# A change to a kernel

A Trainium2 kernel in raw Bass. Each change is traced through the code before it is run; then its result is given, and at the end why.

## The inputs

The reference program's inputs, by name, type and shape:

~~~text
L0_attn_x: float32 [16, 256, 128]
L0_attn_Wq: float32 [128, 128]
L0_attn_Wk: float32 [128, 128]
L0_attn_Wv: float32 [128, 128]
L0_ffn_ln1_w: float32 [128]
L0_ffn_ln1_b: float32 [128]
L0_ffn_ln2_w: float32 [128]
L0_ffn_ln2_b: float32 [128]
L0_ffn_w_qkv: float32 [128, 384]
L0_ffn_b_qkv: float32 [384]
L0_ffn_w_o: float32 [128, 128]
L0_ffn_b_o: float32 [128]
L0_ffn_w_gate: float32 [128, 8]
L0_ffn_w1: float32 [8, 128, 512]
L0_ffn_b1: float32 [8, 512]
L0_ffn_w2: float32 [8, 512, 128]
L0_ffn_b2: float32 [8, 128]
L1_attn_P_q: float32 [16, 128, 64]
L1_attn_P_k: float32 [16, 128, 64]
L1_attn_P_v: float32 [16, 128, 64]
L1_attn_P_o: float32 [16, 128, 64]
L1_ffn_gate_w: float32 [16, 128]
L1_ffn_w1: float32 [16, 128, 256]
L1_ffn_w2: float32 [16, 256, 128]
~~~

## The kernel

This version passes the check below. Parts that the changes do not touch are left out, as marked.

~~~python
from contextlib import ExitStack
import concourse.bass as bass
from concourse import mybir
F32 = mybir.dt.float32
F32R = mybir.dt.float32r
BF16 = mybir.dt.bfloat16
I32 = mybir.dt.int32
U32 = mybir.dt.uint32
ALU = mybir.AluOpType
ACT = mybir.ActivationFunctionType
AX = mybir.AxisListType
ds = bass.ds
P = 128
# ... lines 14 to 18 left out
x_first x_loaded w_loaded p_loaded moe_w_loaded ident_zero ident_ready consts_made zero_ready tables_zeroed dve_step
stats_taken spread_ready root_ready xn_ready yn_ready hb_ready
w_turned w_turned_copied pq_turned pq_copied pk_turned pk_copied a_made a_copied po_turned po_copied b1_turned b1_copied
xt_turned xt_copied qkv_done qk_split v_copied
s_ready s_reduced m_turned m_copied st_ready exp_done pv_done ct_copied ct_turned rec_done o_ready
ot_turned ot_copied wo_done h_added x_added rows_init
rt_turned rt_copied rt_logits rt_kept odds_ready sums_ready sums_kept slots_ready weights_ready
scattered x_in0 x_in1 up_in0 up_in1 down_in0 down_in1 e_turned e_copied e_half e_hidden e_gelu e_out e_added e_stored0 e_stored1
combined base_added
u_ready u_copied s0_ready s1_ready max0_ready max1_ready exp0_done exp1_done diag_masked diag_summed
share_ready v1_ready o1_ready o1_turned o1_copied y_ready y_added out_sent
""".split()
def build(nc, A, out):
    B, S, D = A["L0_attn_x"].shape
    NT = B * S // P
    QT = S // P
    HEADS = 16
    HD = D // HEADS
    GROUPS = 4
    UNITS = 8
    SCALE = 1.0 / float(HD) ** 0.5
    JOBS = 2 * B
    DK = A["L1_attn_P_q"].shape[2]
    DV = A["L1_attn_P_v"].shape[2]
    E0, _, F0 = A["L0_ffn_w1"].shape
    E1, _, F1 = A["L1_ffn_w1"].shape
    TOP = 2
    SLOTS = 256
    STEPS0 = NT * P * TOP // SLOTS + E0
    CAP = int(1.25 * NT * P * TOP / E1)
    CT = CAP // P
# ... lines 50 to 58 stand in the diff
            return into.enter_context(nc.sbuf_tensor(name, shape, dt))
        s = {n: ctx.enter_context(nc.semaphore(n)) for n in SEMAPHORES}
        rows_sent = [ctx.enter_context(nc.semaphore(f"rows_sent{j}")) for j in range(4)]
        m_sent = [ctx.enter_context(nc.semaphore(f"m_sent{j}")) for j in range(4)]
        xs_staged = [ctx.enter_context(nc.semaphore(f"xs_staged{j}")) for j in range(4)]
        x_in, up_in, down_in = ([s[f"{n}{p}"] for p in range(2)] for n in ("x_in", "up_in", "down_in"))
        e_stored = [s["e_stored0"], s["e_stored1"]]
        gathered = [ctx.enter_context(nc.semaphore(f"gathered{k}")) for k in range(8)]
        xg = [nc.dram_tensor("xg0", (ROWS0, D), F32).ap(), nc.dram_tensor("xg1", (ROWS1 + NT * P * TOP, D), F32).ap()]
        yg = [nc.dram_tensor("yg0", (ROWS0, D), F32).ap(), nc.dram_tensor("yg1", (ROWS1, D), F32).ap()]
        X = sb("X", [P, NT, D])
        XN = sb("XN", [P, NT, D])
        YN = sb("YN", [P, NT, D])
        HB = sb("HB", [P, NT, D])
        stats = sb("stats", [P, NT, 6])
        st = sb("st", [P, 6, NT])
        ident = sb("ident", [P, P])
        identb = sb("identb", [P, P], BF16)
        ones = sb("ones", [P, P])
        before = sb("before", [P, P])
        tri0 = sb("tri0", [P, 4, P], BF16)
        tri1 = sb("tri1", [P, 2, 2 * P], BF16)
        wo = sb("wo", [P, D])
        lnw = sb("lnw", [P, 4])
        bqk = sb("bqk", [P, 2])
        bv = sb("bv", [P, D])
        bo = sb("bo", [P, D])
        wqkv = [sb(f"wqkv{a}", [P, 3, D]) for a in range(2)]
        b1T = sb("b1T", [P, E0 * F0 // P])
        b2all = sb("b2all", [P, E0, D])
        wg = [sb("wg0", [P, E0]), sb("wg1", [P, E1])]
        AH = sb("AH", [P, HEADS, D])
        PoT = sb("PoT", [P, HEADS // 2, D])
        Pv = sb("Pv", [P, HEADS * DV])
        xs = [sb(f"xs{a}", [P, QT, D]) for a in range(2)]
        xT = [sb(f"xT{a}", [P, S]) for a in range(2)]
        revi = sb("revi", [P, E1], I32)
        rev = sb("rev", [P, E1])
        stepi = sb("stepi", [P, STEPS0], I32)
        stepf = sb("stepf", [P, STEPS0])
        dumpi = sb("dumpi", [P, NT, TOP], I32)
        dump = sb("dump", [P, NT, TOP])
        capi = sb("capi", [P, E1], I32)
        capb = sb("capb", [P, E1])
        top = sb("top", [P, TOP, NT])
        tj = sb("tj", [P, TOP, NT])
        tw = sb("tw", [P, TOP, NT])
        tmp = sb("tmp", [P, 4, NT])
        slot = sb("slot", [P, TOP, NT])
        slot_to = sb("slot_to", [P, TOP, NT], I32)
        slot_from = sb("slot_from", [P, TOP, NT], I32)
        cnt = sb("cnt", [P, 4, E0])
        cnti = sb("cnti", [P, E0], I32)
        emapf = sb("emapf", [P, STEPS0])
        emap = sb("emap", [P, STEPS0], I32)
        def expert_buffers(into):
            return [dict(x=sb(f"ex{p}", [P, CT, D], F32, into), w1=sb(f"ew1{p}", [P, F0], F32, into),
                         w2=sb(f"ew2{p}", [P, F0 // P, D], F32, into), xT=sb(f"exT{p}", [P, CAP], F32, into),
# ... lines 117 to 123 stand in the diff
        with ExitStack() as early:
            praw = sb("praw", [P, HEADS, DK], F32, early)
            kraw = sb("kraw", [P, HEADS, DK], F32, early)
            oraw = sb("oraw", [P, HEADS, DV], F32, early)
            PqT = sb("PqT", [P, HEADS // 2, D], F32, early)
            PkT = sb("PkT", [P, HEADS // 2, D], F32, early)
        with ExitStack() as routing:
            LG = sb("LG", [P, NT, E1], F32, routing)
            OH = sb("OH", [P, TOP, NT, E1], F32, routing)
            RK = sb("RK", [P, NT, E1], F32, routing)
            TA = sb("TA", [P, NT, E1], F32, routing)
            TB = sb("TB", [P, NT, E1], F32, routing)
            inside = sb("inside", [P, NT, E1], F32, routing)
            total = sb("total", [P, NT, E1], F32, routing)
            rT = [sb(f"rT{p}", [P, 4 * P], F32, routing) for p in range(3)]
        ex = expert_buffers(ctx)
        with ExitStack() as first:
            nat = [sb(f"nat{a}", [P, 4, S], F32R, first) for a in range(2)]
            rows = [sb(f"rows{j}", [P, GROUPS, 2, S], F32R, first) for j in range(4)]
            va = [sb(f"va{j}", [P, QT, HEADS, 32], F32, first) for j in range(4)]
            negm = [sb(f"negm{a}", [P, QT, HEADS], F32, first) for a in range(2)]
            mT = [sb(f"mT{a}", [HEADS, S], F32R, first) for a in range(2)]
            probs = sb("probs", [P, 2, 4, S], F32, first)
            ctxT = sb("ctxT", [P, 4, S], F32, first)
            rec = sb("rec", [P, 2 * HEADS], F32, first)
            o = sb("o", [P, QT, D], F32, first)
            oT = sb("oT", [P, S], F32, first)
        for p in range(2):
            ex[p]["g"] = sb(f"eg{p}", [P, 4, HALF])
        U = [sb(f"U{p}", [P, 4, S]) for p in range(2)]
        EX0 = [sb(f"EX0{p}", [P, 4, P]) for p in range(2)]
        EX1 = [sb(f"EX1{p}", [P, 4, S]) for p in range(2)]
        DG = [sb(f"DG{p}", [P, 2, 4, P]) for p in range(2)]
        nm = [sb(f"nm{p}", [P, 2, 4]) for p in range(2)]
        den = [sb(f"den{p}", [P, QT, HEADS]) for p in range(2)]
        num = [sb(f"num{p}", [P, QT, HEADS]) for p in range(2)]
        share = [sb(f"share{p}", [P, QT, HEADS]) for p in range(2)]
        O1 = sb("O1", [P, HEADS * DV])
        O1T = sb("O1T", [P, HEADS // 2, P])
        ps = ctx.enter_context(nc.psum_tensor("ps", [P, 8, 512], F32))
        ps_s, ps_t, ps_pv, ps_m = ps[:, 0:2, :], ps[:, 2:4, :], ps[:, 4:6, :], ps[:, 6:8, :]
        def flat(ap):
            return ap.rearrange("p a d -> p (a d)")
        block = ctx.enter_context(nc.Block())
        @block.sync
        def _(sp):
            xv = A["L0_attn_x"].rearrange("b (q p) d -> p (b q) d", p=P)
            step = NT // 4
            for i in range(4):
                sp.dma_start(X[:, i * step:(i + 1) * step, :], xv[:, i * step:(i + 1) * step, :]).then_inc(s["x_loaded" if i else "x_first"], 16)
            loads = [(wraw[:, i, :], A[n]) for i, n in enumerate(("L0_attn_Wq", "L0_attn_Wk", "L0_attn_Wv"))]
            loads += [(wqkv[1][:, :, :], A["L0_ffn_w_qkv"].rearrange("d (t e) -> d t e", t=3)), (wo[:, :], A["L0_ffn_w_o"])]
            loads += [(lnw[:, i:i + 1], A[n].rearrange("(d a) -> d a", a=1))
                      for i, n in enumerate(("L0_ffn_ln1_w", "L0_ffn_ln1_b", "L0_ffn_ln2_w", "L0_ffn_ln2_b"))]
            loads += [(bqk[:, t:t + 1], A["L0_ffn_b_qkv"][t * D:(t + 1) * D].rearrange("(e a) -> e a", a=1)) for t in range(2)]
            loads += [(bv[:, :], A["L0_ffn_b_qkv"][2 * D:3 * D].rearrange("(a e) -> a e", a=1).broadcast_to([P, D])),
                      (bo[:, :], A["L0_ffn_b_o"].rearrange("(a e) -> a e", a=1).broadcast_to([P, D])),
                      (b2all[:, :, :], A["L0_ffn_b2"].rearrange("(a e) d -> a e d", a=1).broadcast_to([P, E0, D])),
                      (b1raw[:, :], A["L0_ffn_b1"].rearrange("e (f p) -> (e f) p", p=P)),
                      (wg[0][:, :], A["L0_ffn_w_gate"]), (wg1raw[:, :], A["L1_ffn_gate_w"])]
# ... lines 184 to 194 stand in the diff
                src = (YN, XN)[pas]
                if not isinstance(q, int) or 4 * q + j >= 2:
                    sp.wait_ge(s["xt_turned"], 4 * q + j - 1)
                sp.dma_start(xs[j % 2][:, :, :], src[:, ds(8 * q + 2 * j - 2 * B * pas, 2), :]).then_inc(xs_staged[j], 16)
            def send_rows(q, j):
                q, j = q + j // 4, j % 4
                sp.wait_ge(s["qk_split"], 16 * q + 4 * j + 4)
                for g in range(GROUPS):
                    for role, part, side, m in ((0, 2, 0, 1), (0, 1, 1, 1), (1, 0, 0, 2), (2, 2, 0, 2)):
                        sp.dma_start(rows[j][role:P:4, g, side:side + m, :].bitcast(F32),
                                     nat[j % 2][32 * g:32 * g + 32, part:part + m, :].bitcast(F32)).then_inc(rows_sent[j], 16)
            def send_m(q, j):
                q, j = q + j // 4, j % 4
                sp.wait_ge(s["m_copied"], 4 * q + j + 1)
                for g in range(GROUPS):
                    sp.dma_start(rows[j][31:P:32, g, 0, :].bitcast(F32), mT[j % 2][4 * g:4 * g + 4, :].bitcast(F32)).then_inc(m_sent[j], 16)
            def job(pas, q, j, more=4):
                send_m(q, j + 1)
                if more >= 4:
                    stage(pas, q, j + 4)
                if more >= 3:
                    send_rows(q, j + 3)
            sp.wait_ge(s["yn_ready"], FIRST)
            stage(0, 0, 0)
            stage(0, 0, 1)
            sp.wait_ge(s["rows_init"], 12)
            send_rows(0, 0)
            stage(0, 0, 2)
            send_rows(0, 1)
            stage(0, 0, 3)
# ... lines 225 to 228 left out
            for pas in range(2):
                q0 = half_q * pas
                job(pas, q0, 0)
                with sp.Fori(q0, q0 + half_q - 2) as q:
# ... lines 233 to 239 left out
            sp.wait_ge(s["scattered"], 16 * NT * TOP)
            sp.wait_ge(s["weights_ready"], 1)
            def load_x(i, p):
                sp.dma_start(ex[p]["x"][:, 0:2, :], xg[0][ds(i * SLOTS, SLOTS), :].rearrange("(k p) d -> p k d", p=P)).then_inc(x_in[p], 16)
# ... lines 244 to 274 left out
            with sp.Fori(0, STEPS0 // 2 - 2) as h:
# ... lines 276 to 295 left out
            with sp.Fori(0, BEFORE // 2) as h:
                for p in range(2):
                    stage1(2 * h + p + 2, p)
            sp.wait_ge(s["scattered"], 32 * NT * TOP)
            sp.wait_ge(s["weights_ready"], 2)
            def load_tokens(e, p):
                sp.dma_start(ex[p]["x"][:, :, :], xg[1][ds(e * CAP, CAP), :].rearrange("(k p) d -> p k d", p=P)).then_inc(x_in[p], 16)
# ... lines 303 to 313 left out
            with sp.Fori(0, E1 // 2 - 1) as h:
# ... lines 315 to 324 left out
            with sp.Fori(BEFORE // 2, B // 2 - 1) as h:
# ... lines 326 to 328 left out
            for i in range(4):
                sp.wait_ge(s["combined"], TOP * NT + TOP * step * (i + 1))
# ... lines 331 to 333 left out
        def _(pool):
# ... lines 335 to 341 left out
            pool.memset(zeros[:, :], 0.0).then_inc(s["zero_ready"], 1)
            pool.affine_select(out=before[:, :], in_=before[:, :], compare_op=ALU.is_gt, fill=0.0, base=0,
                               pattern=[[1, P]], channel_multiplier=-1).then_inc(s["consts_made"], 1)
            pool.affine_select(out=tri0[:, :, :], in_=tri0[:, :, :], compare_op=ALU.is_ge, fill=NEVER, base=0,
                               pattern=[[0, 4], [-1, P]], channel_multiplier=1).then_inc(s["consts_made"], 1)
            pool.affine_select(out=tri1[:, :, :], in_=tri1[:, :, :], compare_op=ALU.is_ge, fill=NEVER, base=P,
                               pattern=[[0, 2], [-1, 2 * P]], channel_multiplier=1).then_inc(s["consts_made"], 1)
            pool.memset(ones[:, :], 1.0).then_inc(s["consts_made"], 1)
            pool.iota(revi[:, :], pattern=[[-1, E1]], base=E1, channel_multiplier=0).then_inc(s["consts_made"], 1)
            pool.iota(stepi[:, :], pattern=[[1, STEPS0]], base=0, channel_multiplier=0).then_inc(s["consts_made"], 1)
            pool.iota(dumpi[:, :, :], pattern=[[P * TOP, NT], [1, TOP]], base=ROWS1, channel_multiplier=TOP).then_inc(s["consts_made"], 1)
            pool.iota(capi[:, :], pattern=[[CAP, E1]], base=0, channel_multiplier=0).then_inc(s["consts_made"], 1)
            for j in range(4):
                pool.memset(rows[j][:, :, 0, :].bitcast(F32), 0.0).then_inc(s["rows_init"], 1)
                pool.memset(rows[j][:, :, 1, :].bitcast(F32), 1.0).then_inc(s["rows_init"], 1)
                pool.memset(va[j][:, :, :, :], 0.0).then_inc(s["ident_zero"], 1)
                pool.wait_ge(s["ident_zero"], 5 + j)
                pool.memset(va[j][:, :, :, HD:HD + 1], 1.0).then_inc(s["rows_init"], 1)
            def scatter(l, rows_of, n):
                t, k = n // TOP, n % TOP
                pool.indirect_dma_start(
                    out=xg[l], out_offset=bass.IndirectOffsetOnAxis(ap=slot_to[:, k, t:t + 1].bitcast(U32), axis=0),
                    in_=rows_of[:, t, :], in_offset=None).then_inc(s["scattered"], 16)
            def gather(l, n):
                t, k = n // TOP, n % TOP
                if n >= 8:
                    pool.wait_ge(s["combined"], TOP * NT * l + n - 7)
                pool.indirect_dma_start(
                    out=got[n % 8][:, :], out_offset=None, in_=yg[l],
                    in_offset=bass.IndirectOffsetOnAxis(ap=slot_from[:, k, t:t + 1].bitcast(U32), axis=0)).then_inc(gathered[n % 8], 16)
# ... lines 372 to 380 stand in the diff
            for p in range(2):
                pool.wait_ge(e_stored[p], 16 * (STEPS0 // 2))
            for n in range(TOP * NT):
                gather(0, n)
            def diagonal(n, p):
                pool.wait_ge(s["exp0_done"], n + 1)
                if not (isinstance(n, int) and n < 2):
                    pool.wait_ge(s["diag_summed"], n - 1)
                eye = ident[:, :].unsqueeze(1).broadcast_to([P, 4, P])
                pool.tensor_tensor(DG[p][:, 0], EX0[p][:, :, :], eye, ALU.mult).then_inc(s["diag_masked"], 1)
                pool.wait_ge(s["exp1_done"], n + 1)
                pool.tensor_tensor(DG[p][:, 1], EX1[p][:, :, P:2 * P], eye, ALU.mult).then_inc(s["diag_masked"], 1)
            for n in range(4 * BEFORE):
# ... lines 394 to 413 stand in the diff
                act.wait_ge(s["spread_ready"], r + 1)
                act.activation(st[:, 4, a:b], st[:, 3, a:b], ACT.Sqrt).then_inc(s["root_ready"], 1)
            act.wait_ge(s["ident_ready"], 1)
            act.activation(identb[:, :], ident[:, :], ACT.Copy).then_inc(s["consts_made"], 1)
            root(0, 0, FIRST)
            root(1, 0, FIRST)
            root(2, FIRST, NT)
            root(3, FIRST, NT)
            def exps(n, u, skip=False):
                act.wait_ge(s["st_ready"], 8 * n + u + 1)
                if not skip:
                    act.wait_ge(s["pv_done"], 8 * n + u - 1)
                act.activation(probs[:, u % 2, :, :], ps_t.rearrange("p b (g q) -> p (b g) q", g=2), ACT.Exp,
                               scale=SCALE).then_inc(s["exp_done"], 1)
            def experts():
                def gelu0(i, p):
                    e = act.value_load(emap[0:1, ds(i, 1)], min_val=0, max_val=E0 - 1)
                    act.wait_ge(s["e_hidden"], i + 1)
                    if not isinstance(i, int) or i >= 2:
                        act.wait_ge(s["e_out"], i - 1)
                    for f in range(F0 // P):
                        last = act.activation(ex[p]["g"][:, f, 0:SLOTS], ps[:, 2 * p + f // 2, (f % 2) * SLOTS:(f % 2 + 1) * SLOTS],
                                              ACT.Gelu_apprx_tanh, bias=b1T[:, ds(e * (F0 // P) + f, 1)])
                    last.then_inc(s["e_gelu"], 1)
                act.wait_ge(s["weights_ready"], 1)
                gelu0(0, 0)
                gelu0(1, 1)
                with act.Fori(1, STEPS0 // 2) as h:
                    for p in range(2):
                        gelu0(2 * h + p, p)
            def attention(pas):
# ... lines 445 to 450 left out
                        exps(n, u, new and u < 2)
                        if pas == 0 and not first and u == UNITS - 2:
                            copy_o(n - 1)
                    act.wait_ge(s["pv_done"], 8 * n + 8)
                    if not new:
                        act.wait_ge(s["ct_turned"], n)
                    act.activation(ctxT[:, :, :], ps_pv.rearrange("p b (c q) -> p (b c) q", c=2), ACT.Copy).then_inc(s["ct_copied"], 1)
                n0 = 4 * q0
                last3 = range(n0 + JOBS // 2 - 3, n0 + JOBS // 2)
                job(n0, True, pas == 0)
                if pas:
                    act.wait_ge(s["odds_ready"], 1)
                    act.activation(tmp[:, 1, :], tmp[:, 0, :], ACT.Exp).then_inc(s["odds_ready"], 1)
                with act.Fori(q0, q0 + JOBS // 8 - 1) as q:
                    for j in range(1, 5):
                        job(4 * q + j)
                if pas:
                    experts()
                for n in last3:
                    job(n)
                if pas == 0:
                    copy_o(last3[-1])
            def route(l):
                for n in range(NT // 4):
                    act.wait_ge(s["rt_turned"], NT // 4 * l + n + 1)
                    if n >= 3:
                        act.wait_ge(s["rt_logits"], NT // 4 * l + n - 2)
                    if l == 0:
                        act.activation(rT[n % 3][:, :], ps[:, ROW_BANKS[n % 3], :], ACT.Identity, scale=lnw[:, 2:3], bias=lnw[:, 3:4]).then_inc(s["rt_copied"], 1)
                    else:
# ... lines 481 to 486 stand in the diff
            act.activation(PqT[:, :, :], ps_s.rearrange("p b (c d) -> p (b c) d", d=D), ACT.Copy).then_inc(s["pq_copied"], 1)
            act.wait_ge(s["pk_turned"], 1)
            act.activation(PkT[:, :, :], ps_t.rearrange("p b (c d) -> p (b c) d", d=D), ACT.Copy).then_inc(s["pk_copied"], 1)
            act.wait_ge(s["po_turned"], 1)
            act.activation(PoT[:, :, :], ps_m.rearrange("p b (c d) -> p (b c) d", d=D), ACT.Copy).then_inc(s["po_copied"], 1)
            act.wait_ge(s["a_made"], 1)
            act.activation(AH[:, :, :].rearrange("p (c a) d -> p a c d", a=2), ps[:, 0:4, :].rearrange("p (a b) (c d) -> p a (b c) d", a=2, d=D), ACT.Copy, scale=float(DK) ** 0.5).then_inc(s["a_copied"], 1)
            root(5)
            route(1)
            act.wait_ge(s["odds_ready"], 3)
            act.activation(TA[:, :, :], LG[:, :, :], ACT.Exp, scale=-1.0).then_inc(s["odds_ready"], 1)
            def copy_u(b, g):
                if not (isinstance(b, int) and b == 0 and g < 2):
                    act.wait_ge(s["s1_ready"], 4 * b + g - 1)
                act.wait_ge(s["u_ready"], 5 * b + g + 2)
                act.activation(U[g % 2][:, :, :], ps_s.rearrange("p b (c q) -> p (b c) q", c=2), ACT.Copy).then_inc(s["u_copied"], 1)
            def exps1(b, g, p):
                n, gp = 4 * b + g, g % 2
                if not (isinstance(b, int) and b == 0 and g < 2):
                    act.wait_ge(s["diag_masked"], 2 * n - 2)
                act.wait_ge(s["max0_ready"], n + 1)
                for i in range(4):
                    last = act.activation(EX0[gp][:, i, :], ps[:, 2, i * P:(i + 1) * P], ACT.Exp, bias=nm[gp][:, 0, i:i + 1],
                                          accum_out=den[p][:, 0, 4 * g + i:4 * g + i + 1])
                last.then_inc(s["exp0_done"], 1)
                act.wait_ge(s["max1_ready"], n + 1)
                for i in range(4):
                    last = act.activation(EX1[gp][:, i, :], ps[:, 3 + i // 2, (i % 2) * S:(i % 2 + 1) * S], ACT.Exp, bias=nm[gp][:, 1, i:i + 1],
                                          accum_out=den[p][:, 1, 4 * g + i:4 * g + i + 1])
                last.then_inc(s["exp1_done"], 1)
            def ahead(b, g):
                copy_u(b + (g + 2) // 4, (g + 2) % 4)
            def sequence(b, p, last=False):
                if not (isinstance(b, int) and b < 2):
                    act.wait_ge(s["share_ready"], b - 1)
                for g in range(4):
                    exps1(b, g, p)
                    if not (last and g >= 2):
                        ahead(b, g)
# ... lines 526 to 536 left out
            sequence(0, 0)
            sequence(1, 1)
            sequence(2, 0)
            with act.Fori(1, BEFORE // 2) as h:
                for p in (1, 0):
                    sequence(2 * h + 2 - p, p)
            for e in range(E1):
                gelu1(e, e % 2)
            with act.Fori(BEFORE // 2, B // 2 - 1) as h:
                for p in (1, 0):
                    sequence(2 * h + 2 - p, p)
            sequence(B - 1, 1, last=True)
        @block.vector
        def _(dve):
# ... lines 551 to 596 left out
            def attention(pas):
# ... lines 598 to 645 left out
                def add(n):
# ... lines 647 to 653 left out
                    else:
                        dve.wait_ge(s["o_ready"], 4 * n + 4)
                        x = X[:, ds(2 * n - 2 * B, 2), :]
                        dve.tensor_tensor(x, x, o[:, :, :], ALU.add).then_inc(s["x_added"], 1)
                        dve.wait_ge(s["x_added"], n - B + 1)
# ... lines 659 to 674 left out
                def job(q, j, more, first=False, chain=None, steps_each=0):
                    n, p = 4 * q + j, j % 2
                    of = pas if not isinstance(n, int) else (n + 3) // (JOBS // 2)
                    for u in range(UNITS):
# ... lines 679 to 682 left out
                        for _ in range(steps_each):
                            next(chain, None)
# ... lines 685 to 695 left out
                        if isinstance(n, int) and n > n0 + JOBS // 2 - 4 and pas == 1 and u % 2:
                            combine(0, 2 * (n - n0 - JOBS // 2 + 3) + u // 4, u // 2 % 2)
# ... lines 698 to 700 left out
                chain = ranking(0) if pas else iter(())
                if pas == 0:
                    dve.wait_ge(s["hb_ready"], 1)
                job(q0, 0, 3, True, chain, 3)
                if pas:
                    for j in range(1, 5):
                        job(q0, j, 3, False, chain, 2)
                    for _ in chain:
                        pass
                with dve.Fori(q0 + pas, last) as q:
# ... lines 711 to 718 left out
            def experts():
# ... lines 720 to 736 left out
                with dve.Fori(1, STEPS0 // 2 - 1) as h:
# ... lines 738 to 742 left out
            def combine(l, half, parity):
                h = 2 * half + parity
                added, last = (("x_added", h + 1), ("y_added", 2 * h + 2))[l]
                dve.wait_ge(s[added], last)
                for n in range(4):
                    t, k = n // 2, n % 2
                    x = flat(X[:, ds(2 * h + t, 1), :])
                    dve.wait_ge(gathered[4 * parity + n], 16 * (NT // 4 * l + half + 1))
                    if k:
                        dve.wait_ge(s["combined"], TOP * NT * l + 4 * h + n)
                    dve.scalar_tensor_tensor(out=x, in0=got[4 * parity + n][:, :], scalar=tw[:, k, ds(2 * h + t, 1)], in1=x,
                                             op0=ALU.mult, op1=ALU.add).then_inc(s["combined"], 1)
                    if k and l == 0:
                        dve.wait_ge(s["combined"], 4 * h + n + 1)
                        take_stats(X, 2 * h + t)
            attention(0)
            dve.wait_ge(s["h_added"], B)
# ... lines 760 to 773 left out
            def ranking(l):
# ... lines 775 to 783 left out
                for k in range(TOP):
# ... lines 785 to 860 left out
                else:
                    then(dve.tensor_scalar(tb if a is ta else ta, rk, float(CAP), None, ALU.is_lt))
                    yield
                    ok = tb if a is ta else ta
# ... lines 865 to 867 left out
                for k in range(TOP):
# ... lines 869 to 885 left out
                        yield
                        then(dve.tensor_tensor(slot[:, k, :], slot[:, k, :], tj[:, k, :], ALU.mult))
                        yield
                    else:
                        then(dve.tensor_copy(slot_to[:, k, :], slot[:, k, :]))
                        yield
                    then(dve.tensor_copy(slot_from[:, k, :], slot[:, k, :]))
                    yield
                dve.tensor_copy(tmp[:, 3, :], top[:, 0, :]).then_inc(s["slots_ready"], 1)
                if l == 0:
                    dve.wait_ge(s["odds_ready"], 2)
                    then(dve.tensor_scalar(tmp[:, 2, :], tmp[:, 1, :], 1.0, None, ALU.add))
                    yield
                    then(dve.reciprocal(tw[:, 0, :], tmp[:, 2, :]))
                    yield
                    then(dve.tensor_tensor(tw[:, 1, :], tw[:, 0, :], tmp[:, 1, :], ALU.mult))
                    yield
                else:
                    then(dve.tensor_tensor(tmp[:, 1, :], top[:, 0, :], top[:, 1, :], ALU.add))
                    yield
                    then(dve.tensor_scalar(tmp[:, 1, :], tmp[:, 1, :], 1e-6, None, ALU.add))
                    yield
                    then(dve.reciprocal(tmp[:, 2, :], tmp[:, 1, :]))
                    yield
                    for k in range(TOP):
                        then(dve.tensor_tensor(tw[:, k, :], top[:, k, :], tmp[:, 2, :], ALU.mult))
                        yield
                        then(dve.tensor_tensor(tw[:, k, :], tw[:, k, :], tj[:, k, :], ALU.mult))
                        yield
                then(dve.tensor_copy(tmp[:, 0, :], tw[:, 0, :]))
# ... lines 916 to 921 stand in the diff
            for h in range(12, NT // 2):
                combine(0, h // 2, h % 2)
            layer_norm(5, X, XN, "xn_ready", 2 * NT, 4 * NT)
            route(1)
            def turn_l1(b, p):
                dve.wait_ge(s["u_ready"], 5 * b + 1)
                dve.tensor_copy(xT[p][:, :], ps_s[:, 0, 0:S]).then_inc(s["u_copied"], 1)
            def maxima(b, g):
                n, gp = 4 * b + g, g % 2
                if not (isinstance(n, int) and n < 2):
                    dve.wait_ge(s["exp1_done"], n - 1)
                dve.wait_ge(s["s0_ready"], n + 1)
                dve.tensor_reduce(nm[gp][:, 0, :], ps[:, 2, :].rearrange("p (i k) -> p i k", i=4), AX.X, ALU.max, negate=True).then_inc(s["max0_ready"], 1)
                dve.wait_ge(s["s1_ready"], n + 1)
                dve.tensor_reduce(nm[gp][:, 1, :], ps[:, 3:5, :].rearrange("p b (i k) -> p (b i) k", i=2), AX.X, ALU.max, negate=True).then_inc(s["max1_ready"], 1)
            def diagonal(b, g, p):
                n, gp = 4 * b + g, g % 2
                dve.wait_ge(s["diag_masked"], 2 * n + 2)
                dve.tensor_reduce(num[p][:, :, 4 * g:4 * g + 4], DG[gp][:, :, :, :], AX.X, ALU.add).then_inc(s["diag_summed"], 1)
            def shares(b, p):
                dve.wait_ge(s["exp1_done"], 4 * b + 4)
                dve.wait_ge(s["diag_summed"], 4 * b + 4)
                dve.reciprocal(share[p][:, :, :], den[p][:, :, :]).then_inc(s["rec_done"], 1)
                dve.wait_ge(s["rec_done"], JOBS + b + 1)
                dve.tensor_tensor(share[p][:, :, :], share[p][:, :, :], num[p][:, :, :], ALU.mult).then_inc(s["share_ready"], 1)
                dve.wait_ge(s["share_ready"], b + 1)
            def weigh(b, k, p):
                dve.wait_ge(s["v1_ready"], 2 * b + k + 1)
                dve.tensor_tensor(O1[:, :].rearrange("p (h v) -> p h v", h=HEADS), ps[:, 5:7, :].rearrange("p b (h v) -> p (b h) v", v=DV),
                                  share[p][:, k, :].unsqueeze(2).broadcast_to([P, HEADS, DV]), ALU.mult).then_inc(s["o1_ready"], 1)
            def copy_o(b, k):
                dve.wait_ge(s["o1_turned"], 2 * b + k + 1)
                dve.tensor_copy(O1T[:, :, :], ps[:, 5:7, :].rearrange("p b (c t) -> p (b c) t", t=P)).then_inc(s["o1_copied"], 1)
            def add_y(b, k):
                dve.wait_ge(s["y_ready"], 2 * b + k + 1)
                x = flat(X[:, ds(2 * b + k, 1), :])
                dve.tensor_tensor(x, ps[:, 7, 0:D], x, ALU.add).then_inc(s["y_added"], 1)
            def experts1():
                def turn1(e, p):
                    dve.wait_ge(s["e_turned"], STEPS0 + e + 1)
                    dve.tensor_copy(ex[p]["xT"][:, :], ps[:, 0:2, :].rearrange("p b n -> p (b n)")[:, 0:CAP]).then_inc(s["e_copied"], 1)
                def add1(e, p, h):
                    dve.wait_ge(s["e_out"], STEPS0 + e + 1)
                    dve.wait_ge(e_stored[p], 16 * (STEPS0 // 2) + 16 * h)
                    dve.tensor_copy(ex[p]["y"][:, :, :], ps[:, 6:8, :].rearrange("p b (k d) -> p (b k) d", d=D)[:, 0:CT, :]).then_inc(s["e_added"], 1)
                turn1(0, 0)
                with dve.Fori(0, E1 // 2 - 1) as h:
                    for p in range(2):
                        turn1(2 * h + p + 1, 1 - p)
                        add1(2 * h + p, p, h)
# ... lines 972 to 978 stand in the diff
                maxima(b, 0)
                rank()
                if prev:
                    diagonal(b - 1, 3, 1 - p)
                    shares(b - 1, 1 - p)
                    weigh(b - 1, 0, 1 - p)
                    copy_o(b - 1, 0)
                maxima(b, 1)
                rank()
                if prev:
                    weigh(b - 1, 1, 1 - p)
                    add_y(b - 1, 0)
                if nxt:
                    turn_l1(b + 1, 1 - p)
                diagonal(b, 0, p)
                if pair is not None:
                    combine(1, *pair)
                maxima(b, 2)
                rank()
                if prev:
                    copy_o(b - 1, 1)
                diagonal(b, 1, p)
                if pair is not None:
                    combine(1, pair[0] + pair[1], 1 - pair[1])
                maxima(b, 3)
                rank()
# ... lines 1005 to 1012 stand in the diff
            for b in range(1, RANKED):
                sequence(b, b % 2, chain=chain, steps_each=6)
            for _ in chain:
                pass
            with dve.Fori(RANKED // 2, BEFORE // 2) as h:
# ... lines 1018 to 1036 stand in the diff
            pe.wait_ge(s["w_loaded"], 16 * W_LOADS)
            for t in range(3):
                pe.transpose(ps_pv[:, 0, t * D:(t + 1) * D], wraw[:, t, :], ident[:, :])
            pe.transpose(ps_pv[:, 1, 0:E1], wg1raw[:, :], ident[0:E1, 0:E1])
            nb = E0 * F0 // P
            pe.transpose(ps_pv[:, 1, E1:E1 + nb], b1raw[:, :], ident[0:nb, 0:nb]).then_inc(s["w_turned"], 1)
            def attention(pas):
                q0 = JOBS // 8 * pas
                n0 = 4 * q0
                def turn_x(q, j):
                    q, j = q + j // 4, j % 4
                    pe.wait_ge(xs_staged[j], 16 * q + 16)
                    for k in range(QT):
                        last = pe.transpose(ps_m[:, 1, k * P:(k + 1) * P], xs[j % 2][:, k, :], ident[:, :])
                    last.then_inc(s["xt_turned"], 1)
                def project(q, j):
                    w = wqkv[1 - (pas if not isinstance(q, int) else (4 * q + j) // (JOBS // 2))]
                    pe.wait_ge(s["xt_copied"], 4 * q + j + 1)
                    for t in range(2):
                        pe.matmul(ps_m[:, 1, t * S:(t + 1) * S], w[:, t, :], xT[j % 2][:, :], start=True, stop=True)
                    for k in range(QT):
                        last = pe.matmul(ps_m[:, 0, S + k * P:S + (k + 1) * P], xT[j % 2][:, k * P:(k + 1) * P], w[:, 2, :], start=True, stop=True)
                    last.then_inc(s["qkv_done"], 1)
                def scores(n, j, u, dst=ps_s, ahead=0):
                    c, ip, sq = u // 4, u // 2 % 2, u % 2
                    if not isinstance(n, int) or 8 * n + u > ahead:
                        pe.wait_ge(s["s_reduced"], 8 * n + u - ahead)
                    for dg in range(2):
                        for di in range(2):
                            r = slice(32 * (2 * ip + di), 32 * (2 * ip + di) + 31)
                            last = pe.matmul(dst[:, di, dg * S:(dg + 1) * S], rows[j][r, 2 * c + dg, 0, sq * P:(sq + 1) * P],
# ... lines 1068 to 1074 left out
                def scores_t(n, j, u):
                    c, ip, kt = u // 4, u // 2 % 2, u % 2
                    if not (isinstance(n, int) and n == 0 and u == 0):
                        pe.wait_ge(s["exp_done"], 8 * n + u)
# ... lines 1079 to 1084 left out
                def values(n, j, u):
                    c, ip, kt = u // 4, u // 2 % 2, u % 2
                    pe.wait_ge(s["exp_done"], 8 * n + u + 1)
# ... lines 1088 to 1111 left out
                def job(q, j, more, first=False):
# ... lines 1113 to 1116 left out
                    for u in range(UNITS):
# ... lines 1118 to 1141 left out
                        if not first:
                            if u == 4:
                                projected(n + 4 if more >= 3 else 2 * B)
# ... lines 1145 to 1172 left out
                with pe.Fori(q0, last) as q:
# ... lines 1174 to 1176 left out
                if pas:
# ... lines 1178 to 1180 left out
                    projected(2 * B)
# ... lines 1182 to 1194 left out
            def experts():
# ... lines 1196 to 1232 left out
                with pe.Fori(1, STEPS0 // 2 - 1) as h:
# ... lines 1234 to 1268 left out
            pe.wait_ge(s["h_added"], B)
# ... lines 1270 to 1272 left out
            pe.wait_ge(s["x_added"], B)
# ... lines 1274 to 1331 left out
            def experts1():
# ... lines 1333 to 1360 left out
                with pe.Fori(0, E1 // 2 - 1) as h:
# ... lines 1362 to 1371 left out
            def sequence(b, p, h_next, prev=True, nxt=True):
                scores1(b, 0, p)
                if prev:
                    values1(b - 1, 0, 1 - p)
                keys(b, 2, p)
                if prev:
                    turn_o(b - 1, 0)
                scores1(b, 1, p)
                if prev:
                    values1(b - 1, 1, 1 - p)
                keys(b, 3, p)
                if prev:
                    output1(b - 1, 0)
                if nxt:
                    turn_x1(b + 1, 1 - p, h_next)
                scores1(b, 2, p)
                if prev:
                    turn_o(b - 1, 1)
                if nxt:
                    keys(b + 1, 0, 1 - p)
                if isinstance(b, int) and b == 0:
                    sums(1, ps[:, 5, 0:NT * E1], ps[:, 6, 0:NT * E1])
                scores1(b, 3, p)
                if prev:
                    output1(b - 1, 1)
                if nxt:
                    keys(b + 1, 1, 1 - p)
# ... lines 1399 to 1401 left out
            sequence(0, 0, 0, prev=False)
            pe.wait_ge(s["sums_kept"], 2)
            with pe.Fori(0, BEFORE // 2) as h:
                sequence(2 * h + 1, 1, h + 1)
                sequence(2 * h + 2, 0, h + 1)
            pe.wait_ge(s["u_copied"], 5 * BEFORE + 3)
            pe.wait_ge(s["exp1_done"], 4 * BEFORE)
            pe.wait_ge(s["o1_copied"], 2 * BEFORE - 2)
            pe.wait_ge(s["y_added"], 2 * BEFORE - 2)
            experts1()
            pe.wait_ge(s["e_added"], STEPS0 + E1)
            with pe.Fori(BEFORE // 2, B // 2 - 1) as h:
                sequence(2 * h + 1, 1, h + 1)
                sequence(2 * h + 2, 0, h + 1)
            sequence(B - 1, 1, 0, nxt=False)
            for k in range(QT):
                values1(B - 1, k, 1)
                turn_o(B - 1, k)
                output1(B - 1, k)
# ... lines 1421 to 1438 left out
~~~

## The check

Each version is built for the chip and then run in the instruction-level simulator with its race detector on. The run must end, and the outputs must be finite and agree with the reference within bounds. A version can fail by a data race, a semaphore race, a deadlock, NaN or inf, wrong values, a read of memory that it has not written, or a refusal by the build. The simulator fills memory that was never written with NaN and refuses most reads of bytes that still belong to an earlier tile.

## Change 1, to the kernel above

~~~diff
--- before.py
+++ after.py
@@ -50,9 +50,10 @@
     ROWS0 = STEPS0 * SLOTS
     ROWS1 = E1 * CAP
     HALF = CAP // 2
+    ZEROINGS = (ROWS0 + ROWS1) // 1024
     FIRST = 8
     RANKED = 3
-    BEFORE = 11
+    BEFORE = 9
     assert S == 256 and D == P and CAP % P == 0 and F0 == 512 and F1 == 256 and ROWS0 % P == 0
     with ExitStack() as ctx:
         def sb(name, shape, dt=F32, into=ctx):
@@ -117,7 +118,7 @@
                          y=sb(f"ey{p}", [P, CT, D], F32, into)) for p in range(2)]
         got = [sb(f"got{k}", [P, D]) for k in range(8)]
         with ExitStack() as early:
-            zeros = sb("zeros", [P, 2048], F32, early)
+            zeros = sb("zeros", [P, 1024], F32, early)
             wraw = sb("wraw", [P, 3, D], F32, early)
             b1raw = sb("b1raw", [E0 * F0 // P, P], F32, early)
             wg1raw = sb("wg1raw", [E1, D], F32, early)
@@ -184,11 +185,6 @@
             for dst, src in loads:
                 sp.dma_start(dst, src).then_inc(s["w_loaded"], 16)
             assert len(loads) == W_LOADS
-            sp.wait_ge(s["zero_ready"], 1)
-            for table, n in ((xg[0], ROWS0), (xg[1], ROWS1)):
-                v = table[0:n, :].rearrange("(p r) c -> p (r c)", p=P)
-                for c in range(0, n, 2048):
-                    sp.dma_start(v[:, c:c + 2048], zeros[:, :]).then_inc(s["tables_zeroed"], 16)
             def stage(pas, q, j):
                 q, j = q + j // 4, j % 4
                 pas = pas if not isinstance(q, int) else q // (JOBS // 8)
@@ -372,9 +368,19 @@
             pool.wait_ge(s["xn_ready"], NT)
             pool.wait_ge(s["w_loaded"], 16 * W_LOADS)
             pool.tensor_tensor(HB[:, :, :], XN[:, :, :], bo[:, :].unsqueeze(1).broadcast_to([P, NT, D]), ALU.add).then_inc(s["hb_ready"], 1)
+            pool.wait_ge(s["zero_ready"], 1)
+            pool.wait_ge(s["exp_done"], 1)
+            sent = 0
+            for table, n in ((xg[0], ROWS0), (xg[1], ROWS1)):
+                v = table[0:n, :].rearrange("(p r) c -> p (r c)", p=P)
+                for c in range(0, n, 1024):
+                    if sent:
+                        pool.wait_ge(s["tables_zeroed"], 16 * sent)
+                    pool.dma_start(v[:, c:c + 1024], zeros[:, :]).then_inc(s["tables_zeroed"], 16)
+                    sent += 1
             pool.wait_ge(s["h_added"], B)
             pool.tensor_tensor(X[:, :, :], X[:, :, :], HB[:, :, :], ALU.add).then_inc(s["base_added"], 1)
-            pool.wait_ge(s["tables_zeroed"], 160)
+            pool.wait_ge(s["tables_zeroed"], 16 * sent)
             pool.wait_ge(s["slots_ready"], 1)
             for n in range(TOP * NT):
                 scatter(0, YN, n)
@@ -394,20 +400,18 @@
                 if n == 4 * RANKED:
                     pool.wait_ge(s["slots_ready"], 2)
                 diagonal(n, n % 2)
-                m = n - 4 * RANKED
-                for m in range(max(2 * m, 0), min(max(2 * m + 2, 0), TOP * NT)):
+                m = 3 * (n - 4 * RANKED)
+                for m in range(max(m, 0), min(max(m + 3, 0), TOP * NT)):
                     scatter(1, XN, m)
             for p in range(2):
                 pool.wait_ge(e_stored[p], 16 * (STEPS0 // 2 + E1 // 2))
-            m = 0
+            sent = 0
             for n in range(4 * BEFORE, 4 * B):
                 diagonal(n, n % 2)
-                if n % 4 or n == 4 * BEFORE:
-                    for m in range(m, min(m + 4, TOP * NT)):
+                if (n % 4 or n == 4 * BEFORE) if n < 4 * (BEFORE + 4) else n % 4 == 1:
+                    for m in range(sent, min(sent + 4, TOP * NT)):
                         gather(1, m)
-                    m += 1
-            for m in range(m, TOP * NT):
-                gather(1, m)
+                    sent = min(sent + 4, TOP * NT)
         @block.scalar
         def _(act):
             def root(r, a=0, b=NT):
@@ -481,6 +485,7 @@
                         act.activation(rT[n % 3][:, :], ps[:, ROW_BANKS[n % 3], :], ACT.Copy).then_inc(s["rt_copied"], 1)
             attention(0)
             root(4)
+            act.wait_ge(s["tables_zeroed"], 16 * ZEROINGS)
             route(0)
             attention(1)
             act.wait_ge(s["pq_turned"], 1)
@@ -916,6 +921,7 @@
                 yield
                 dve.tensor_copy(tmp[:, 1, :], tw[:, 1, :]).then_inc(s["weights_ready"], 1)
                 dve.wait_ge(s["weights_ready"], l + 1)
+            dve.wait_ge(s["tables_zeroed"], 16 * ZEROINGS)
             route(0)
             dve.wait_ge(s["base_added"], 1)
             attention(1)
@@ -972,7 +978,7 @@
                 turn1(E1 - 1, 1)
                 add1(E1 - 2, 0, E1 // 2 - 1)
                 add1(E1 - 1, 1, E1 // 2 - 1)
-            def sequence(b, p, prev=True, nxt=True, pair=None, chain=None, steps_each=0):
+            def sequence(b, p, prev=True, nxt=True, pair=None, chain=None, steps_each=0, late=None):
                 def rank():
                     for _ in range(steps_each):
                         next(chain, None)
@@ -1005,8 +1011,10 @@
                 if prev:
                     add_y(b - 1, 1)
                 diagonal(b, 2, p)
-                if pair is not None and nxt:
+                if pair is not None:
                     combine(1, pair[0] + 1, pair[1])
+                if late is not None:
+                    combine(1, late // 2, late % 2)
             turn_l1(0, 0)
             chain = ranking(1)
             sequence(0, 0, prev=False, chain=chain, steps_each=6)
@@ -1018,19 +1026,18 @@
                 for p in (1, 0):
                     sequence(2 * h + 2 - p, p)
             experts1()
-            with dve.Fori(BEFORE // 2, B // 2 - 1) as h:
+            with dve.Fori(BEFORE // 2, BEFORE // 2 + 2) as h:
                 sequence(2 * h + 1, 1, pair=(3 * h - 3 * (BEFORE // 2), 0))
                 sequence(2 * h + 2, 0, pair=(3 * h - 3 * (BEFORE // 2) + 1, 1))
-            pair = 3 * (B - 1 - BEFORE)
-            sequence(B - 1, 1, nxt=False, pair=(pair // 2, 0))
+            for b in range(BEFORE + 4, B):
+                sequence(b, b % 2, nxt=(b < B - 1), late=b - 1)
             diagonal(B - 1, 3, 1)
             shares(B - 1, 1)
             for k in range(QT):
                 weigh(B - 1, k, 1)
                 copy_o(B - 1, k)
                 add_y(B - 1, k)
-            for h in range(pair + 2, NT // 2):
-                combine(1, h // 2, h % 2)
+            combine(1, (B - 1) // 2, (B - 1) % 2)
         @block.tensor
         def _(pe):
             pe.wait_ge(s["ident_ready"], 1)
~~~

### Trace

1. Hunks in order.
- `ZEROINGS` is new; `BEFORE` goes from 11 to 9.
- `zeros` shrinks from 2048 to 1024 columns in the first `early` region.
- The sync queue loses its `zero_ready` wait and the ten zeroing DMAs.
- Pool gains `exp_done >= 1` and serial zeroing DMAs on `tables_zeroed`; the old 160 becomes `16 * sent`.
- Pool scatters three per diagonal instead of two, and the layer-1 gathers get a new schedule.
- Scalar and vector each wait `tables_zeroed` before `route(0)`.
- Vector `sequence` gains `late`, and the tail combines are rearranged.

2. Sizes. `FIRST = 8`, `step = NT // 4` and the old tail `range(pair + 2, NT // 2)` fit B=16, NT=32. Token slots are 32*128*2 = 8192. ROWS1 is 1.25*8192 = 10240. The old 160 means ten DMAs of 2048, so ROWS0 = 10240, E0 = 8 and STEPS0 = 40. E1 = 16 gives CAP = 640, and `NT * E1` = 512 fits a bank. So `ZEROINGS` = 20480 // 1024 = 20, and each table takes exactly ten full chunks. `sent` ends at 20, and 320 matches on all three engines.

3. Zeroing on Pool. Is the source written first? `pool.memset(zeros...)` posts `zero_ready`, and Pool waits for it. Could intermediate waits be met by different DMAs? The Trainium skill's DMA page warns that two DMAs in flight on one semaphore can fill each other's counts. Here `pool.wait_ge(s["tables_zeroed"], 16 * sent)` precedes each later DMA, so only one is ever in flight. The operands are plain fp32 [128,1024] SBUF to DRAM, legal from this queue.

4. Can `exp_done >= 1` hang? The first exp needs projections, `rows_init`, and vector work. Pool posts `rows_init` and `hb_ready` before this wait, and the zeroing needs nothing from vector's `route(0)`. `h_added` is waited on afterwards, as before. Scalar and vector stop at 320 only after `attention(0)`, whose printed parts ask no later increment of Pool. No cycle.

5. Who overwrites `zeros` while Pool still reads it, now later than before? The second `early` region, `routing` and `ex` reuse the base of the first region. `LG` covers bytes 0 to 2047 and `OH` 2048 to 6143, over `zeros` at 0 to 4095. Their writer is vector, `LG` in `route(0)` and `OH` later in `ranking(0)`, both now behind `dve.wait_ge(s["tables_zeroed"], 16 * ZEROINGS)`. `rT` starts at 16 KiB, beyond `zeros`; scalar waits anyway. `load_x` into `ex` follows `scattered`, which Pool posts after 320. The loads of `praw` are left out; the same bytes serve `ex` during the layer-0 experts, so an earlier load would be clobbered.

6. `wraw`, `b1raw` and `wg1raw` move down 4 KiB. Their readers are the first tensor transposes, which post `w_turned`, before routing writes. Nothing after the region shifts, since the region closes before the next opens. The removed sync wait had ordered only the zeroing DMAs.

7. Tables. Scatters to both tables follow Pool's own wait for 320, so zero-then-scatter order holds for xg0 and xg1. Readers go through `scattered`.

8. Scatter count with 36 leading diagonals. For n=11, m=-3 and the range is (0,0). n=12 gives 0..2; n=32 gives 60..62; n=33 gives 63 only; n=34 gives range(66,64), empty. All 64 go out, so sync's `32 * NT * TOP` = 2048 is reached. `slots_ready >= 2` at n=12 is still fed by the ranking chain, drained before vector's b=3.

9. `BEFORE` = 9 on each engine. Tensor: b=0, then h=0..3 gives 1..8, experts, h=4..6 gives 9..14, then 15. Scalar: 0,1,2, then h=1..3 gives 3..8, experts, 9..14, 15. Vector: 0..2, 3..8, experts, h=4,5 gives 9..12, then the Python loop 13..15. Sync stages up to 2*3+1+2 = 9 before the experts, exactly what `turn_x1(9)` in sequence 8 needs. The bodies of `stage1` and lines 326 to 328 are left out. Tensor's waits become 48, 36, 16, 16: u copies through (9, 1), 36 exps, and outputs of b up to 7. All are produced before the experts.

10. Which combines run? With pair (0,0) at b=9: h=0, 1, 2. Pair (1,1) at b=10: 3, 4, 5. Pair (3,0) at b=11: 6, 7, 8. Pair (4,1) at b=12: 9, 10, 11. `late` gives 12, 13, 14 at b=13, 14, 15, and the closing call gives 15. Each h occurs once and ascending, as `combined` and the output waits require.

11. Are `y_added` waits reachable in one vector stream? Combine h needs 2h+2. At b=12 the third, h=11, needs 24, and `add_y(11, 1)` stands just before it. h=10 needs 22, met during b=11. `late=b-1` needs 2b, met by `add_y(b - 1, 1)` above it. h=15 needs 32, met by the last `add_y`.

12. Gather schedule. n=36 issues 0..3, 37: 4..7, 38: 8..11, 39: 12..15; n=40 none; 41..43 reach 27; 45..47 reach 39; 49..51 reach 51; then 53, 57, 61 issue 52..55, 56..59, 60..63. Total 64.

13. Can Pool block a diagonal that vector needs before the combine Pool awaits?
- At n=38, gather 11 needs combined 64+4, that is h=0, which vector does after diagonal (9,0), served by n=36. Diagonal 38 precedes the gathers, so vector's (9,2) is fed.
- At n=39, gathers need h=1, done after (9,1).
- n=41 needs h=2, done in b=9 after (9,2). n=42 needs h=3 and n=43 needs h=4; each is combined after (10,0) and (10,1), whose diagonals were issued first.
- n=51 needs h=10, done after (12,1).
- n=53 needs h=11 from b=12; n=57 needs h=12 from b=13; n=61 needs h=13 from b=14. Each is earlier work.
In the other direction, h=11 after (12,2) uses gathers 44..47 from n=50, and h=12 uses 48..51 from n=51. No cycle.

14. Buffer reuse. `got[n % 8]` is refilled only after `combined` reaches 64+n-7, the count after use n-8. Combine's `16 * (8 + half + 1)` matches the eighth-turn count of each buffer.

15. Weighing. Every printed count closes. The riskiest new access is Pool's late read of `zeros` under routing's `LG` and `OH`, closed by the vector wait before `route(0)`; next is the gather order, closed by step 13. The remaining doubt lies in left-out lines that might touch that region. The forecast is a pass.

Verdict before the run: it passes the check (chance of passing: 88 in 100).

### Result

The version passed the check.

## Why change 1 passed

A near version deadlocked:

~~~text
DeadlockException: Deadlock detected!
simulate(): machine quiescent with 24 timeline(s) still parked — deadlock:
  Core 0: PL waits for DVE, DVE waits for PL.
  The program has branches, so an instruction said to be still to come may never run.
  Core 0: PL is stuck at I-2433 (RegisterMove, just before kernel.py:365): combined (Sem176) is 116 and must be >= 117. DVE I-7279 (TensorScalarPtr, kernel.py:758) would add 1, but comes 12 instructions after I-7258, where DVE is stuck; 11 more instructions would add to it.
  Core 0: DVE is stuck at I-7258 (TensorReduce, kernel.py:946): diag_masked (Sem186) is 112 and must be >= 114. PL I-2449 (TensorTensor, kernel.py:396) would add 1, but comes 9
~~~

From that version to this one:

~~~diff
--- before.py
+++ after.py
@@ -409,5 +409,5 @@
             for n in range(4 * BEFORE, 4 * B):
                 diagonal(n, n % 2)
-                if n % 4 or n == 4 * BEFORE:
+                if (n % 4 or n == 4 * BEFORE) if n < 4 * (BEFORE + 4) else n % 4 == 1:
                     for m in range(sent, min(sent + 4, TOP * NT)):
                         gather(1, m)
~~~

The tightest place is the Pool's gather order against the vector engine's combines. On Pool each layer-1 `gather` from m = 8 on waits `combined >= 64 + m - 7`, and any diagonal behind it on the same queue waits too. The rule, from the code: no gather may wait for a combine that needs a diagonal Pool has not yet issued.

In the near version `if n % 4 or n == 4 * BEFORE` issued gathers 52..55, 56..59 and 60..63 at n = 53, 54 and 55. Gather 60 needs 64 + 53 = 117. The message shows `combined` at 116, which is h = 0 to 12 done. The next add belongs to h = 13, which vector runs as `late` in b = 14, after `diagonal(b, 2, p)`. Vector was already stopped at diagonal n = 56, wanting `diag_masked` 114 against 112. Pool issues that diagonal only after gathers 60..63. Each waits for the other.

Here `n % 4 == 1`, from n = 52 on, puts 52..55, 56..59 and 60..63 at n = 53, 57 and 61. By n = 57 the needed h = 12 belongs to b = 13. At n = 61, h = 13 needs only diagonals up to n = 58, which Pool has already issued. The two versions differ in that condition alone.

The trace in hindsight. The forecast was right. Step 13 decided it, with steps 10 and 12: it ties gathers 52..55, 56..59 and 60..63 to h = 11, 12 and 13, all combined without a diagonal that Pool has yet to issue.

Step 15 ranks the `zeros` reuse above the gather order; the near run shows that the gather order was the place that broke. Steps 4, 5 and 9 rest partly on left-out lines: `attention(0)`, the `praw` load and the body of `stage1`. The pass settles those for the simulator. The NT = 32 inferred in step 2 agrees with the message: 116 is 64 plus 13 combines of four. A run on a chip is not run.

To carry over. When gathers that wait for a consumer's progress are interleaved on one queue with work that same consumer needs, work out for each gather which combine frees its buffer, and check that this combine needs no diagonal issued later on that queue. Check the last trips separately, where the consumer's rate changes.
